# A change to a kernel

A Trainium2 kernel in raw Bass. Each change is traced through the code before it is run; then its result is given, and at the end why.

## The inputs

From the reference program:

~~~python
kernel_name = 'mk_xattn_ffn_d1_seqx_r4_1ec210'
~~~

The reference program's inputs, by name, type and shape:

~~~text
x: float32 [4, 512, 512]
ctx_512: float32 [4, 1601, 128]
L0_xattn_Wq: float32 [2048, 512]
L0_xattn_w_kc_q: float32 [16, 128, 384]
L0_xattn_w_kc_kv: float32 [16, 128, 128]
L0_xattn_W_qr: float32 [16, 384, 64]
L0_xattn_W_kr: float32 [16, 128, 64]
L0_xattn_Wo: float32 [512, 2048]
L0_ffn_router_w: float32 [512, 8]
L0_ffn_router_b: float32 [8]
L0_ffn_expert_w: float32 [8, 512, 512]
L0_ffn_expert_b: float32 [8, 512]
L0_ffn_proj_w: float32 [512, 512]
L0_ffn_proj_b: float32 [512]
L0_ffn_norm_w: float32 [512]
~~~

## The kernel

This version passes the check below. Parts that the changes do not touch are left out, as marked.

~~~python
from contextlib import ExitStack
import numpy as np
import concourse.bass as bass
from concourse import mybir
F32 = mybir.dt.float32
F32R = mybir.dt.float32r
U32 = mybir.dt.uint32
ACT = mybir.ActivationFunctionType
ALU = mybir.AluOpType
AX = mybir.AxisListType
P = 128
B, S, D = 4, 512, 512
L, C = 1601, 128
H, K, CQ, R = 16, 128, 384, 64
E = 8
LT = (L + P - 1) // P
LR = L - (LT - 1) * P
ST = S // P
KD = D // P
QT = CQ // P
CH = 402
CHUNKS = [(c * CH, min(CH, L + 1 - c * CH), min(CH, L - c * CH)) for c in range(4)]
GROUPS = [range(4 * g, min(4 * g + 4, LT)) for g in range(4)]
HW = S // 2
NT = B * ST
# ... lines 26 to 32 stand in the diff
    def __init__(self, h, n, p, fold, stored=None, next_batch=None):
        self.h, self.n, self.p, self.fold, self.stored, self.next_batch = h, n, p, fold, stored, next_batch
    def has(self, d):
        return self.h is None or 0 <= self.h + d < H
def heads_of(eng, b, step, first=True, last=True):
    n0 = b * H
    for h in (0, 1):
        step(Place(h, n0 + h, h % 2, first, stored=None if first else b))
    with eng.Fori(1, H // 2 - 1) as i:
        for p in (0, 1):
            step(Place(None, n0 + i * 2 + p, p, first))
    for h in range(H - 2, H + 1):
        step(Place(h, n0 + h, h % 2, first, next_batch=None if last else b + 1))
def batches(eng, step):
    step(0, True, False)
    with eng.Fori(1, B - 1) as b:
        step(b, False, False)
    step(B - 1, False, True)
def build(nc, x, kv, w_first, w_fold, w_score, router_w, router_b, expert_w, expert_b, proj_w,
          proj_b, norm_w, rope_q, rope_k, iota, out):
    with ExitStack() as ctx:
        sem = lambda name: ctx.enter_context(nc.semaphore(name))
        x1_dram = nc.dram_tensor("x1_scratch", (P, NT, D), F32).ap()
        fold_g = nc.dram_tensor("g_scratch", (H, P, CQ), F32).ap()
        fold_o = nc.dram_tensor("wo_scratch", (H, P, D), F32).ap()
        x1_stored = sem("x1_stored")
        with ExitStack() as mem:
            early = {name: mem.enter_context(nc.sbuf_tensor("early_" + name, shape, F32))
                     for name, shape in EARLY.items()}
        everyone = lambda v: v.rearrange("(a n) -> a n", a=1).broadcast_to([P, v.shape[0]])
# ... lines 63 to 81 stand in the diff
        kv_in = shared.enter_context(nc.sbuf_tensor("kv_in", [P, LT, C], F32))
    xnT = pair("xnT", [P, KD, S])
    wq = pair("wq", [P, D])
    wr = pair("wr", [P, 2 * CQ])
    qk = pair("qk", [P, S])
    qr = pair("qr", [P, QT, S])
    x_next = sb("x_next", [P, ST, D])
    trig_k = sb("trig_k", [P, 2, LT, C // 2])
    cos_q = sb("cos_q", [P, QT, S])
    sin_q = sb("sin_q", [P, QT, S])
    straight = sb("straight", [P, QT, S])
    turned_q = sb("turned_q", [P, QT, S])
    with ExitStack() as shared:
        fold_in = shared.enter_context(nc.sbuf_tensor("fold_in", [P, C + D], F32))
        score_in = shared.enter_context(nc.sbuf_tensor("score_in", [R, CQ + C], F32))
    xn = [sb(f"xn{p}", [P, D]) for p in (0, 1)]
    sb("fold_rest", [P, C + D + CQ + C - 2 * D])
    wq_in = sb("wq_in", [P, D])
    wr_in = sb("wr_in", [P, 2 * CQ])
    kvT = pair("kvT", [P, LT * P])
    kvl = pair("kvl", [P, LT, C])
    wo = pair("wo", [P, D])
    qc = [pair(f"qc{p}", [P, S]) for p in (0, 1)]
    ctxT = pair("ctxT", [P, S])
    e32 = [sb(f"e32_{p}", [P, L + 1]) for p in (0, 1)]
    x1 = sb("x1", [P, ST, D])
    wo_in = sb("wo_in", [P, D])
    ident = sb("ident", [P, P])
# ... lines 110 to 116 stand in the diff
    var = sb("var", [P, ST])
    std = sb("std", [P, ST])
    rstd = sb("rstd", [P, ST])
# ... lines 120 to 122 left out
    eT = [pair(f"eT{f}", [P, LT, HW]) for f in (0, 1)]
    psum = lambda name, shape: mem.enter_context(nc.psum_tensor(name, shape, F32))
# ... lines 125 to 128 left out
    tables_in, kv_loaded, x_in = sem("tables_in"), sem("kv_loaded"), sem("x_in")
    rotary_in = sem("rotary_in")
    score_loaded, fold_loaded = sem("score_loaded"), sem("fold_loaded")
    made_g, made_o, copied_g, copied_o = sem("made_g"), sem("made_o"), sem("copied_g"), sem("copied_o")
    g_stored, o_stored = sem("g_stored"), sem("o_stored")
    wq_loaded, wr_loaded, wo_loaded = sem("wq_loaded"), sem("wr_loaded"), sem("wo_loaded")
    ident_zero, ident_ready, pad_ready = sem("ident_zero"), sem("ident_ready"), sem("pad_ready")
    stat_made, var_ready, eps_added, std_ready, rstd_ready, xn_ready = (sem("stat_made"), sem("var_ready"),
        sem("eps_added"), sem("std_ready"), sem("rstd_ready"), sem("xn_ready"))
    kv_mult, kv_roped, kv_hi, kv_lo = sem("kv_mult"), sem("kv_roped"), sem("kv_hi"), sem("kv_lo")
    pro_turned, pro_hi, pro_lo = sem("pro_turned"), sem("pro_hi"), sem("pro_lo")
    wq_hi, wq_lo, wo_hi, wo_lo = sem("wq_hi"), sem("wq_lo"), sem("wo_hi"), sem("wo_lo")
    wr_hi, wr_lo = sem("wr_hi"), sem("wr_lo")
    scores_ready, max_part, nmax_ready = sem("scores_ready"), sem("max_part"), sem("nmax_ready")
    exp_done, sum_done, recip_done = sem("exp_done"), sem("sum_done"), sem("recip_done")
    e_turned, e_hi, e_lo = sem("e_turned"), sem("e_hi"), sem("e_lo")
    pv_done, ctx_hi, ctx_lo = sem("pv_done"), sem("ctx_hi"), sem("ctx_lo")
    qa_ready, qa_hi, qa_lo = sem("qa_ready"), sem("qa_hi"), sem("qa_lo")
    qb_ready, rope_mult, rope_sum = sem("qb_ready"), sem("rope_mult"), sem("rope_sum")
    rope_hi, rope_lo = sem("rope_hi"), sem("rope_lo")
    qc_ready, qc_hi, qc_lo = sem("qc_ready"), sem("qc_hi"), sem("qc_lo")
    op_ready, op_done = sem("op_ready"), sem("op_done")
    f32 = lambda ap: ap.bitcast(F32)
    with nc.Block() as block:
        @block.sync
        def _(sp):
            one = lambda t, h: t[bass.ds(h, 1)].rearrange("a p n -> (a p) n")
            def load_inputs(b, first):
                if not first:
                    sp.wait_ge(op_done, b * 64 - 60)
                sp.dma_start(x_next[:], x[bass.ds(b, 1)].rearrange("a (t p) d -> p (a t) d", p=P)).then_inc(x_in, 16)
# ... lines 160 to 162 left out
                kv_b = kv[bass.ds(b, 1)]
                sp.dma_start(kv_in[:, 0:LT - 1, :], kv_b[:, 0:(LT - 1) * P].rearrange("a (t p) c -> p (a t) c", p=P)).then_inc(kv_loaded, 16)
                sp.dma_start(kv_in[0:LR, LT - 1, :], kv_b[:, (LT - 1) * P:L].rearrange("a p c -> (a p) c")).then_inc(kv_loaded, 16)
            def load_weights(b, first, last):
                if first:
                    return load_and_fold()
                def load_query(h, free):
                    sp.wait_ge(wq_lo, free)
                    sp.dma_start(wq_in[:], one(w_first, h)[:, 0:D]).then_inc(wq_loaded, 16)
                def load_rotary(h, free):
                    sp.wait_ge(wr_lo, free)
                    sp.dma_start(wr_in[:, 0:CQ], one(w_first, h)[:, D:WQ]).then_inc(wr_loaded, 16)
                    sp.dma_start(wr_in[:, CQ:2 * CQ], one(fold_g, h)).then_inc(wr_loaded, 16)
                def load_out(h, free):
                    sp.wait_ge(wo_lo, free)
                    sp.dma_start(wo_in[:], one(fold_o, h)).then_inc(wo_loaded, 16)
# ... lines 179 to 199 left out
            def load_and_fold():
# ... lines 201 to 209 left out
                def load_fold(h):
                    sp.wait_ge(made_o, h)
                    sp.dma_start(fold_in[:], one(w_fold, h)).then_inc(fold_loaded, 16)
                def store_g(h):
                    sp.wait_ge(copied_g, h + 1)
                    sp.dma_start(one(fold_g, h), wr_in[:, CQ:2 * CQ]).then_inc(g_stored, 16)
                def store_o(h):
                    sp.wait_ge(copied_o, h + 1)
                    sp.dma_start(one(fold_o, h), wo_in[:]).then_inc(o_stored, 16)
                def place(n, has):
# ... lines 220 to 228 left out
                sp.dma_start(wq_in[:], one(w_first, 0)[:, 0:D]).then_inc(wq_loaded, 16)
                sp.dma_start(wr_in[:, 0:CQ], one(w_first, 0)[:, D:WQ]).then_inc(wr_loaded, 16)
                sp.wait_ge(pro_turned, 4)
                sp.dma_start(score_in[:], one(w_score, 0)).then_inc(score_loaded, 16)
                sp.dma_start(fold_in[:], one(w_fold, 0)).then_inc(fold_loaded, 16)
# ... lines 234 to 241 left out
                place(0, at(0))
                with sp.Fori(1, H - 3) as n:
                    place(n, lambda d: True)
                for h in range(H - 3, H):
                    place(h, at(h))
                load_inputs(1, False)
                store_o(H - 1)
            load_inputs(0, True)
            sp.dma_start(cos_q[:], rope_q[0]).then_inc(tables_in, 16)
# ... lines 251 to 258 stand in the diff
            pool.wait_ge(ident_zero, 1)
            nc.gpsimd.affine_select(out=ident[:], in_=ident[:], compare_op=ALU.not_equal, fill=1.0, base=0,
                                    pattern=[[-1, P]], channel_multiplier=1).then_inc(ident_ready, 1)
            def low(out, full, high):
                return nc.gpsimd.tensor_tensor(out, full, f32(high), ALU.subtract)
            def first_low(n):
                pool.wait_ge(wq_hi, n + 1)
                low(wq[1][:], wq_in[:], wq[0][:]).then_inc(wq_lo, 1)
            def rotary_low(n):
                pool.wait_ge(wr_hi, n + 1)
                low(wr[1][:], wr_in[:], wr[0][:]).then_inc(wr_lo, 1)
            def rope(n, m):
                pool.wait_ge(rope_mult, n * 3 + max(2, m + 1))
                nc.gpsimd.tensor_tensor(straight[:, m, :], straight[:, m, :], turned_q[:, m, :], ALU.add).then_inc(rope_sum, 1)
            def rope_low(n, m):
                pool.wait_ge(rope_hi, n * 3 + (m + 1))
                low(qr[1][:, m, :], straight[:, m, :], qr[0][:, m, :]).then_inc(rope_lo, 1)
            def head(at):
# ... lines 277 to 279 left out
                if at.has(-1):
                    pool.wait_ge(wo_hi, n)
                    low(wo[1][:], wo_in[:], wo[0][:]).then_inc(wo_lo, 1)
# ... lines 283 to 301 left out
        def _(pe):
            def split_product(out, w, xx, first, last):
# ... lines 304 to 317 stand in the diff
                    pe.wait_ge(qa_lo, n + 1)
                else:
# ... lines 320 to 322 left out
            def chain_c(n):
                pe.wait_ge(rope_mult, n * 3 + 3)
                for m in range(QT):
# ... lines 326 to 328 left out
                    mm = split_product(item_bank[:], w, [t[:, m, :] for t in qr], m == 0, m == QT - 1)
                mm.then_inc(qc_ready, 1)
            def scores(at, t, c):
# ... lines 332 to 334 left out
                if t > 0 or at.h != 0:
                    pe.wait_ge(exp_done, at.n * 16 + (4 * t + c - 3))
                q = [w[:, t * P:(t + 1) * P] for w in qc[at.p]]
                split_product(score_bank[:, c, 0:width], q, [k[:, lo:lo + width] for k in kvT], True, True).then_inc(scores_ready, 1)
            def turn(n, h, t, g, added=None):
                if g < 3:
                    last_key = min((GROUPS[g][-1] + 1) * P, L)
                    pe.wait_ge(exp_done, n * 16 + (4 * t + -(-last_key // CH)))
# ... lines 343 to 346 left out
                for i, lt in enumerate(GROUPS[g]):
                    rows = min(P, L - lt * P)
                    mm = nc.tensor.transpose(turn_bank[g % 2][0:rows, i, :], e32[t % 2][:, lt * P:lt * P + rows], ident[:])
                mm.then_inc(e_turned, 1)
            def fold_score(n, bank):
                pe.wait_ge(score_loaded, n * 16 + 16)
                for m in range(QT):
                    mm = nc.tensor.matmul(bank[:, m * P:(m + 1) * P], score_in[:, m * P:(m + 1) * P],
                                          score_in[:, CQ:CQ + C], start=True, stop=True)
                mm.then_inc(made_g, 1)
# ... lines 357 to 361 left out
            def context(n, half, part, first=False):
# ... lines 363 to 368 left out
                for lt in range(LT):
                    rows = min(P, L - lt * P)
                    mm = nc.tensor.matmul(out, kvl[kp][0:rows, lt, :], eT[half][ep][0:rows, lt, :],
                                          start=(part == 0 and lt == 0), stop=(part == 2 and lt == LT - 1))
                if part == 2:
                    mm.then_inc(pv_done, 1)
# ... lines 375 to 388 left out
            def outputs_before(n, t, bank, any_before):
                before, heads = (t - 1, 1) if t > 0 else (ST - 1, 2)
                those = [j for j in range(ST) if OUT_STAGE[j] == before and j % 2 == bank]
                return n * 4 + (those[-1] + 1 - heads * 4) if those and any_before else None
            def head(at):
                n = at.n
                for t in range(ST):
                    for c in range(4):
# ... lines 397 to 404 left out
                        if t == 0 and at.has(-1):
                            turn(n - 1, None, ST - 1, c, outputs_before(n, 0, c, at.has(-2)))
                    if t == 0:
                        if at.has(-1):
                            context(n - 1, 0, 2)
# ... lines 410 to 416 stand in the diff
                        if at.has(2) and at.fold:
                            pe.wait_ge(e_lo, n * 16 + 3)
# ... lines 419 to 442 left out
            def turn_inputs(b, first, g):
# ... lines 444 to 447 left out
                if g < 4:
                    pe.wait_ge(xn_ready, b * 4 + (g + 1))
                    for k in range(KD):
                        mm = nc.tensor.transpose(turn_bank[g % 2][:, k, :], xn[g % 2][:, k * P:(k + 1) * P], ident[:])
                else:
                    if g == 4:
                        pe.wait_ge(kv_roped, b * 2 + 2)
                    for i, lt in enumerate(GROUPS[g - 4]):
                        mm = nc.tensor.transpose(turn_bank[g % 2][:, i, :], kv_r[:, lt, :], ident[:])
                mm.then_inc(pro_turned, 1)
            def batch(b, first, last):
                n0 = b * H
# ... lines 460 to 466 stand in the diff
                for m in range(QT):
                    chain_b(n0, m)
# ... lines 469 to 478 left out
        def _(act):
            def hi(out, in_):
                return nc.scalar.activation(out, in_, ACT.Copy)
            def chain_hi(n, m):
                act.wait_ge(rope_sum, n * 3 + (m + 1))
                hi(qr[0][:, m, :], straight[:, m, :]).then_inc(rope_hi, 1)
            def turn_hi(n, h, t, g):
# ... lines 486 to 490 left out
                hi(eT[half][0][0:rows, 4 * g:4 * g + k, (t % 2) * P:(t % 2 + 1) * P], turn_bank[g % 2][0:rows, 0:k, :]).then_inc(e_hi, 1)
            def query_weights_hi(n, first=False):
                act.wait_ge(wq_loaded, n * 16 + 16)
                if not first:
                    act.wait_ge(qa_ready, n)
                hi(wq[0][:], wq_in[:]).then_inc(wq_hi, 1)
            def rotary_weights_hi(n, fold, first=False):
# ... lines 498 to 504 left out
                hi(wr[0][:], wr_in[:]).then_inc(wr_hi, 1)
# ... lines 506 to 563 left out
            def batch(b, first, last):
# ... lines 565 to 574 left out
                act.wait_ge(qa_ready, n0 + 1)
                hi(qk[0][:], item_bank[:]).then_inc(qa_hi, 1)
# ... lines 577 to 586 left out
                hi(kvl[0][:], kv_r[:]).then_inc(kv_hi, 1)
                act.wait_ge(qc_ready, n0 + 1)
                hi(qc[0][0][:], item_bank[:]).then_inc(qc_hi, 1)
# ... lines 590 to 594 left out
            act.dma_start(x1_dram[:, B * ST - ST:B * ST, :], x1[:]).then_inc(x1_stored, 16)
        @block.vector
        def _(dve):
            def low(out, full, high):
                return nc.vector.tensor_tensor(out, full, f32(high), ALU.subtract)
            def chain_rope(n, m, first=False):
# ... lines 601 to 603 left out
                nc.vector.tensor_tensor(straight[:, m, :], item_bank[:], cos_q[:, m, :], ALU.mult)
                if m < 2:
                    nc.vector.tensor_tensor(turned_q[:, 1 - m, :], item_bank[:], sin_q[:, m, :], ALU.mult).then_inc(rope_mult, 1)
                else:
                    nc.vector.tensor_tensor(turned_q[64:P, m, :], item_bank[0:64, :], sin_q[0:64, m, :], ALU.mult)
                    nc.vector.tensor_tensor(turned_q[0:64, m, :], item_bank[64:P, :], sin_q[64:P, m, :], ALU.mult).then_inc(rope_mult, 1)
            def turn_lo(n, t, g):
                dve.wait_ge(e_hi, n * 16 + (4 * t + g + 1))
                half, k = t // 2, len(GROUPS[g])
                rows = P if g < 3 else LR
# ... lines 614 to 624 stand in the diff
                    dve.wait_ge(wr_lo, n)
                    dve.wait_ge(g_stored, n * 16)
# ... lines 627 to 633 left out
            def context_lo(n, half):
                dve.wait_ge(ctx_hi, n * 2 + (half + 1))
                cols = slice(half * HW, (half + 1) * HW)
# ... lines 637 to 642 stand in the diff
                so_far = x_next if first else x1
                nc.vector.scalar_tensor_tensor(x1[:, j, :], out, recip[:, p, j:j + 1], so_far[:, j, :],
                                               ALU.mult, ALU.add).then_inc(op_done, 1)
            def norm_stats(b):
                dve.wait_ge(x_in, b * 16 + 16)
                for t in range(ST):
                    nc.vector.bn_stats(stats[:, t, :], x_next[:, t, :]).then_inc(stat_made, 1)
                dve.wait_ge(stat_made, b * 4 + 4)
                nc.vector.memset(rsum[:], 0.0)
                for t in range(ST):
                    nc.vector.bn_aggr(mv[:, t, :], stats[:, t, :]).then_inc(var_ready, 1)
                dve.wait_ge(var_ready, b * 4 + 4)
                nc.vector.tensor_scalar(var[:], mv[:, :, 1], LN_EPS, None, ALU.add).then_inc(eps_added, 1)
            def norm(b, t):
                if t == 0:
                    dve.wait_ge(std_ready, b + 1)
                    nc.vector.reciprocal(rstd[:], std[:]).then_inc(rstd_ready, 1)
# ... lines 660 to 662 left out
                nc.vector.tensor_scalar(xn[t % 2][:], x_next[:, t, :], mv[:, t, 0:1], rstd[:, t:t + 1],
                                        ALU.subtract, ALU.mult).then_inc(xn_ready, 1)
# ... lines 665 to 668 left out
            def rope_keys_products(b, first):
# ... lines 670 to 672 left out
                nc.vector.tensor_tensor(two(kv_t[:, :, 0:hc]), two(kv_in[:, :, hc:C]), trig(1, 0, fc), ALU.mult).then_inc(kv_mult, 1)
                nc.vector.tensor_tensor(two(kv_t[:, :, hc:C]), two(kv_in[:, :, 0:hc]), trig(1, fc, hc), ALU.mult).then_inc(kv_mult, 1)
                nc.vector.tensor_tensor(two(kv_r[:]), two(kv_in[:]), trig(0, 0, hc), ALU.mult).then_inc(kv_mult, 1)
            def rope_keys_sums(b):
                dve.wait_ge(kv_mult, b * 3 + 3)
                nc.vector.tensor_tensor(kv_r[:, :, 0:hc], kv_r[:, :, 0:hc], kv_t[:, :, 0:hc], ALU.subtract).then_inc(kv_roped, 1)
                nc.vector.tensor_tensor(kv_r[:, :, hc:C], kv_r[:, :, hc:C], kv_t[:, :, hc:C], ALU.add).then_inc(kv_roped, 1)
            def head(at):
                n = at.n
                for t in range(ST):
                    if t == 2 and at.has(-1):
                        context_lo(n - 1, 1)
                    for c, (_, _, width) in enumerate(CHUNKS):
                        if at.has(0):
                            dve.wait_ge(scores_ready, n * 16 + (4 * t + c + 1))
                            nc.vector.tensor_reduce(mx[:, c:c + 1], score_bank[:, c, 0:width], AX.X, ALU.max).then_inc(max_part, 1)
                        if t > 0 and at.has(0):
                            turn_lo(n, t - 1, c)
                        if t == 0 and at.has(-1):
                            turn_lo(n - 1, ST - 1, c)
# ... lines 693 to 702 stand in the diff
                            if at.fold:
                                copy_o(n - 1)
                        if at.has(1):
                            dve.wait_ge(qa_hi, n + 2)
                            low(qk[1][:], item_bank[:], qk[0][:]).then_inc(qa_lo, 1)
# ... lines 708 to 714 left out
                    if t == 2:
                        if at.has(1):
                            chain_rope(n + 1, 2)
                        if at.has(-1):
                            if at.h == 1 and at.stored is not None:
                                dve.wait_ge(x1_stored, at.stored * 16)
# ... lines 721 to 726 left out
                    if t == 3:
                        if at.has(1):
                            dve.wait_ge(qc_hi, n + 2)
                            low(qc[1 - at.p][1][:], item_bank[:], qc[1 - at.p][0][:]).then_inc(qc_lo, 1)
# ... lines 731 to 733 left out
                    if t == 0 and at.h == H - 1 and at.next_batch is not None:
                        dve.wait_ge(qa_ready, n + 1)
# ... lines 736 to 749 left out
            def first_rope(n, m):
                dve.wait_ge(rope_mult, n * 3 + max(2, m + 1))
                nc.vector.tensor_tensor(straight[:, m, :], straight[:, m, :], turned_q[:, m, :], ALU.add).then_inc(rope_sum, 1)
            def batch(b, first, last):
# ... lines 754 to 762 left out
                low(qk[1][:], item_bank[:], qk[0][:]).then_inc(qa_lo, 1)
# ... lines 764 to 777 left out
                low(qr[1][:, 2, :], straight[:, 2, :], qr[0][:, 2, :]).then_inc(rope_lo, 1)
                dve.wait_ge(qc_hi, n0 + 1)
                low(qc[0][1][:], item_bank[:], qc[0][0][:]).then_inc(qc_lo, 1)
# ... lines 781 to 783 left out
                low(kvl[1][:], kv_r[:], kvl[0][:]).then_inc(kv_lo, 1)
# ... lines 785 to 788 left out
            norm(0, 0)
            norm(0, 1)
# ... lines 791 to 797 stand in the diff
    with ExitStack() as whole:
        pw_in = whole.enter_context(nc.sbuf_tensor("pw_in", [P, KD, D], F32))
    pw_lo = sb("pw_lo", [P, KD, D], F32R)
# ... lines 801 to 807 stand in the diff
    ident = sb("ident2", [P, P])
    x_res, z, y = sb("x_res", [P, D]), sb("z", [P, D]), sb("y", [P, D])
    hid = [sb(f"hid{i}", [P, D]) for i in (0, 1)]
    z_res = [sb(f"z_res{p}", [P, D]) for p in (0, 1)]
    comb = [sb(f"comb{p}", [P, D]) for p in (0, 1)]
    small = sb("small", [P, 64])
    col = lambda i, n=1: small[:, i:i + n]
    stats, mv, var, std, rstd = col(0, 6), col(6, 2), col(8), col(9), col(10)
    ss, ms, rms, rrms = col(11), col(12), col(13), col(14)
    diff, ratio, den, w1, w2, idxf = col(15), col(16), col(17), col(18), col(19), col(20, 2)
    logits, top, hot1, hot2 = col(24, 8), col(32, 8), col(40, 8), col(48, 8)
    idx = sb("idx", [P, 8], U32)
    full_w = [sb(f"full_w{p}", [P, E]) for p in (0, 1)]
    psum = lambda name, shape: mem.enter_context(nc.psum_tensor(name, shape, F32))
    hid_bank = [psum(f"hid_bank{i}", [P, D]) for i in range(4)]
    comb_bank, z_bank = psum("comb_bank", [P, KD, P]), psum("z_bank", [P, KD, P])
    proj_bank, router_bank = psum("proj_bank", [P, D]), psum("router_bank", [P, D])
    names = """pw_in w_hi w_lo rw_hi rw_lo xn_in res_in res_ready id_zero id_ready
        z_stat z_mv z_var z_std z_rstd z_ready z_turned z_hi z_lo routed route_step diff_ready ratio_ready
# ... lines 827 to 843 stand in the diff
        @block.gpsimd
        def _(pool):
            nc.gpsimd.memset(ident[:], 0.0).then_inc(s["id_zero"], 1)
            pool.wait_ge(s["id_zero"], 1)
# ... lines 848 to 854 stand in the diff
                pool.wait_ge(s["fin_ready"], n + 1)
                pool.wait_ge(s["res_in"], n * 16 + 16)
                nc.gpsimd.tensor_tensor(y[:], y[:], x_res[:], ALU.add).then_inc(s["out_ready"], 1)
                pool.wait_ge(s["out_ready"], n + 1)
# ... lines 859 to 876 stand in the diff
        def _(pe):
            def split_product(out_ap, w, xx, first, last):
# ... lines 879 to 881 left out
            def turn(bank, src, done):
                for k in range(KD):
                    mm = nc.tensor.transpose(bank[:, k, :], src[:, k * P:(k + 1) * P], ident[:])
                mm.then_inc(done, 1)
            def over_width(bank, w, x_of, done):
                for k in range(KD):
                    mm = split_product(bank, [t[:, k, :] for t in w], x_of(k), k == 0, k == KD - 1)
                mm.then_inc(done, 1)
            def turn_z(n):
                pe.wait_ge(s["z_ready"], n + 1)
# ... lines 892 to 898 stand in the diff
                    if at.has(0):
                        if at.h == 0:
                            pe.wait_ge(s["w_lo"], e + 1)
                        if at.h != 0 or e >= 4:
                            pe.wait_ge(s["hid_added"], n * E + (e - 3))
                        over_width(hid_bank[e % 4][:], zT[p], lambda k: [t[:, e * KD + k, :] for t in ew], s["hid_ready"])
                    if e == 2 and at.has(-1):
                        pe.wait_ge(s["comb_step"], n * E)
# ... lines 907 to 909 left out
                    if e == 4 and at.has(-1):
                        if at.h == 1:
                            pe.wait_ge(s["w_lo"], E + 1)
                        pe.wait_ge(s["comb_lo"], n)
                        over_width(proj_bank[:], combT, lambda k: [t[:, k, :] for t in pw], s["projected"])
# ... lines 915 to 918 left out
            pe.wait_ge(s["rw_lo"], 1)
# ... lines 920 to 922 left out
        def _(act):
            def hi(out_ap, in_):
                return nc.scalar.activation(out_ap, in_, ACT.Copy)
            def z_root(n):
                act.wait_ge(s["z_var"], n + 1)
                nc.scalar.activation(std, var, ACT.Sqrt).then_inc(s["z_std"], 1)
            def z_high(n, p):
                act.wait_ge(s["z_turned"], n + 1)
                hi(zT[p][0][:], z_bank[:]).then_inc(s["z_hi"], 1)
            def ratio_of(n):
                act.wait_ge(s["diff_ready"], n + 1)
                nc.scalar.activation(ratio, diff, ACT.Exp).then_inc(s["ratio_ready"], 1)
            def tile(at):
                n, p = at.n, at.p
                for e in range(E):
                    if at.has(0):
                        act.wait_ge(s["hid_added"], n * E + (e + 1))
# ... lines 940 to 945 stand in the diff
                    if e == 4 and at.has(1):
                        z_high(n + 1, 1 - p)
# ... lines 948 to 950 left out
                    if e == 6 and at.has(1):
                        ratio_of(n + 1)
                    if e == 6 and at.has(-1):
                        act.wait_ge(s["ms_ready"], n)
                        nc.scalar.activation(rms, ms, ACT.Sqrt).then_inc(s["rms_ready"], 1)
# ... lines 956 to 974 stand in the diff
        def _(dve):
            def low(out_ap, full, high):
                return nc.vector.tensor_tensor(out_ap, full, f32(high), ALU.subtract)
            def z_stats(n):
                if not (isinstance(n, int) and n == 0):
                    dve.wait_ge(s["xn_in"], n * 16)
                nc.vector.bn_stats(stats, x_norm[:]).then_inc(s["z_stat"], 1)
                dve.wait_ge(s["z_stat"], n + 1)
                nc.vector.memset(col(56), 0.0)
                nc.vector.bn_aggr(mv, stats).then_inc(s["z_mv"], 1)
                dve.wait_ge(s["z_mv"], n + 1)
                nc.vector.tensor_scalar(var, small[:, 7:8], LN_EPS, None, ALU.add).then_inc(s["z_var"], 1)
            def z_norm(n):
                dve.wait_ge(s["z_std"], n + 1)
                nc.vector.reciprocal(rstd, std).then_inc(s["z_rstd"], 1)
# ... lines 990 to 992 left out
                nc.vector.tensor_scalar(z[:], x_norm[:], small[:, 6:7], rstd, ALU.subtract, ALU.mult).then_inc(s["z_ready"], 1)
            def z_low(n, p):
                dve.wait_ge(s["z_hi"], n + 1)
                low(zT[p][1][:], z_bank[:], zT[p][0][:]).then_inc(s["z_lo"], 1)
# ... lines 997 to 1021 stand in the diff
                dve.wait_ge(s["act_done"], n * E + (e + 1))
                w = full_w[p][:, e:e + 1]
                if e == 0:
                    dve.wait_ge(s["weights_ready"], n + 1)
                    nc.vector.tensor_scalar(comb[p][:], hid[0][:], w, None, ALU.mult).then_inc(s["comb_step"], 1)
                else:
                    dve.wait_ge(s["comb_step"], n * E + e)
                    nc.vector.scalar_tensor_tensor(comb[p][:], hid[e % 2][:], w, comb[p][:], ALU.mult, ALU.add).then_inc(s["comb_step"], 1)
            def tile(at):
                n, p = at.n, at.p
                for e in range(E):
                    if at.has(0):
                        dve.wait_ge(s["hid_ready"], n * E + (e + 1))
                        if at.h != 0 or e >= 2:
                            dve.wait_ge(s["comb_step"], n * E + (e - 1))
                        nc.vector.tensor_tensor(hid[e % 2][:], hid_bank[e % 4][:], eb[:, e, :], ALU.add).then_inc(s["hid_added"], 1)
                        if e >= 1:
# ... lines 1039 to 1044 stand in the diff
                        dve.wait_ge(s["comb_hi"], n)
                        low(combT[1][:], comb_bank[:], combT[0][:]).then_inc(s["comb_lo"], 1)
                    if e == 4 and at.has(1):
                        z_low(n + 1, 1 - p)
                    if e == 5 and at.has(-1):
# ... lines 1050 to 1053 left out
                        nc.vector.tensor_tensor(y[:], proj_bank[:], z_res[1 - p][:], ALU.add).then_inc(s["y_ready"], 1)
                    if e == 6 and at.has(-1):
                        dve.wait_ge(s["squared"], n)
                        nc.vector.tensor_scalar(ms, ss, 1.0 / D, RMS_EPS, ALU.mult, ALU.add).then_inc(s["ms_ready"], 1)
                    if e == 5 and at.has(2):
                        z_stats(n + 2)
# ... lines 1060 to 1063 left out
                    if e == 7 and at.has(-1):
                        dve.wait_ge(s["rms_ready"], n)
                        nc.vector.reciprocal(rrms, rms).then_inc(s["rrms_ready"], 1)
                        dve.wait_ge(s["rrms_ready"], n)
                        nc.vector.scalar_tensor_tensor(y[:], y[:], rrms, nw[:], ALU.mult, ALU.mult).then_inc(s["fin_ready"], 1)
                if at.has(0):
                    combine(at, E - 1)
            def weights_low(e):
# ... lines 1072 to 1083 stand in the diff
            heads_of(dve, 0, tile)
def _rope(length, dim):
    inv = np.float32(1.0) / np.float32(10000.0) ** (np.arange(0, dim, 2, dtype=np.float32) / np.float32(dim))
    f = np.arange(length, dtype=np.float32)[:, None] * inv[None, :].astype(np.float32)
    return np.repeat(np.sin(f), 2, axis=-1), np.repeat(np.cos(f), 2, axis=-1)
def _layout(inputs):
    a = {k: np.asarray(v) for k, v in inputs.items()}
    order = np.r_[0:128, 192:320, 128:192, 320:384]
    wq = a["L0_xattn_Wq"].reshape(H, K, KD, P).transpose(0, 3, 2, 1).reshape(H, P, D)
# ... lines 1093 to 1105 left out
    ew = a["L0_ffn_expert_w"].reshape(E, KD, P, D).transpose(0, 2, 1, 3)
    pw = a["L0_ffn_proj_w"].reshape(KD, P, D).transpose(1, 0, 2)
    rw = a["L0_ffn_router_w"].reshape(KD, P, E).transpose(1, 0, 2)
# ... lines 1109 to 1113 left out
def kernel(**inputs):
# ... lines 1115 to 1118 left out
    args = [nc.dram_tensor(k, v.shape, mybir.dt.from_np(v.dtype), kind="ExternalInput").ap()
            for k, v in arrays.items()]
    args.append(nc.dram_tensor("out_dram", (B, S, D), F32, kind="ExternalOutput").ap())
    build(nc, *args)
    return _run(nc, [arrays], core_ids=[0]).results[0]["out_dram"]
~~~

## The check

Each version is built for the chip and then run in the instruction-level simulator with its race detector on. The run must end, and the outputs must be finite and agree with the reference within bounds. A version can fail by a data race, a semaphore race, a deadlock, NaN or inf, wrong values, a read of memory that it has not written, or a refusal by the build. The simulator fills memory that was never written with NaN and refuses most reads of bytes that still belong to an earlier tile. The race detector takes semaphore waits and drains, with what follows from them, as order. Queue order serves between TensorE's matmuls and transposes, except in the row-tile case below; on another engine it does not order a compute instruction's write after an earlier compute instruction's read, whatever the distance. It also counts as data races, when nothing orders them, two engines on one PSUM bank and 32-partition quadrant, reads included; two matmuls from different row tiles of one tiling mode into one bank and quadrant; and two Pool instructions in which different Q7 cores both read or both write the same 16 partitions, the cores being counted from each operand's start partition. A wait on an engine's compute instruction covers its earlier compute instructions. Most reads of SBUF or PSUM bytes last written under another tensor's name are refused, padding included.

## Change 1, to the kernel above

~~~diff
--- before.py
+++ after.py
@@ -26,7 +26,6 @@
 LN_EPS, RMS_EPS = 1e-5, 1e-6
 WQ = D + CQ
 OUT_STAGE = (2, 2, 3, 3)
-AK = 2
 EARLY = {"ew": [P, E * KD, D], "eb": [P, E, D], "pb": [P, D], "nw": [P, D], "x_norm": [P, D],
          "rw_in": [P, KD, E], "rb": [P, E], "lane": [P, E]}
 class Place:
@@ -63,19 +62,22 @@
         expert_inputs = [(early["x_norm"][:], x1_dram[:, 0, :]), (early["rw_in"][:], router_w),
                          (early["lane"][:], iota), (early["rb"][:], everyone(router_b)),
                          (early["pb"][:], everyone(proj_b)), (early["nw"][:], everyone(norm_w))]
+        experts_in = sem("experts_in")
+        weights_in = [sem(f"expert_weights_in{e}") for e in range(E)]
         for e in range(E):
-            expert_inputs.append((early["ew"][:, e * KD:(e + 1) * KD, :], expert_w[e]))
             expert_inputs.append((early["eb"][:, e, :], everyone(expert_b[e])))
-        experts_in = sem("experts_in")
+        expert_inputs = [(place, src, experts_in) for place, src in expert_inputs]
+        for e in range(E):
+            expert_inputs.append((early["ew"][:, e * KD:(e + 1) * KD, :], expert_w[e], weights_in[e]))
         with ExitStack() as mem:
             attention(nc, mem, sem, x, kv, w_first, w_fold, w_score, fold_g, fold_o, rope_q, rope_k,
-                      x1_dram, x1_stored, expert_inputs, experts_in)
+                      x1_dram, x1_stored, expert_inputs)
         with ExitStack() as mem:
             kept = [mem.enter_context(nc.sbuf_tensor("kept_" + name, shape, F32R if name == "ew" else F32))
                     for name, shape in EARLY.items()]
-            experts(nc, mem, sem, x1_dram, x1_stored, early, kept[0], experts_in, proj_w, out)
+            experts(nc, mem, sem, x1_dram, x1_stored, early, kept[0], experts_in, weights_in, proj_w, out)
 def attention(nc, mem, sem, x, kv, w_first, w_fold, w_score, fold_g, fold_o, rope_q, rope_k, x1_dram,
-              x1_stored, expert_inputs, experts_in):
+              x1_stored, expert_inputs):
     sb = lambda name, shape, dt=F32: mem.enter_context(nc.sbuf_tensor(name, shape, dt))
     pair = lambda name, shape: (sb(name + "_hi", shape, F32R), sb(name + "_lo", shape, F32R))
     with ExitStack() as shared:
@@ -110,7 +112,7 @@
     mx = sb("mx", [P, 4])
     nmax = sb("nmax", [P, 2, ST])
     sums = sb("sums", [P, 2, ST, 4])
-    rsum = sb("rsum", [P, 1])
+    rsum = sb("rsum", [P, ST])
     recip = sb("recip", [P, 2, ST])
     stats = sb("stats", [P, ST, 6])
     mv = sb("mv", [P, ST, 2])
@@ -251,8 +253,8 @@
             sp.dma_start(sin_q[:], rope_q[1]).then_inc(tables_in, 16)
             batches(sp, load_weights)
             sp.wait_ge(qc_lo, B * H)
-            for place, src in expert_inputs:
-                sp.dma_start(place, src).then_inc(experts_in, 16)
+            for place, src, arrived in expert_inputs:
+                sp.dma_start(place, src).then_inc(arrived, 16)
         @block.gpsimd
         def _(pool):
             nc.gpsimd.memset(ident[:], 0.0).then_inc(ident_zero, 1)
@@ -304,14 +306,12 @@
                 nc.tensor.matmul(out, w[0], xx[0], start=first, stop=False)
                 nc.tensor.matmul(out, w[0], xx[1], start=False, stop=False)
                 return nc.tensor.matmul(out, w[1], xx[0], start=False, stop=last)
-            def chain_a(n, part):
-                if part[0] == 0:
-                    pe.wait_ge(wq_lo, n + 1)
-                for k in part:
+            def chain_a(n):
+                pe.wait_ge(wq_lo, n + 1)
+                for k in range(KD):
                     w = [t[:, k * P:(k + 1) * P] for t in wq]
                     mm = split_product(item_bank[:], w, [t[:, k, :] for t in xnT], k == 0, k == KD - 1)
-                if part[-1] == KD - 1:
-                    mm.then_inc(qa_ready, 1)
+                mm.then_inc(qa_ready, 1)
             def chain_b(n, m):
                 if m == 0:
                     pe.wait_ge(wr_lo, n + 1)
@@ -410,7 +410,7 @@
                             if at.fold:
                                 fold_output(n - 1)
                         if at.has(1):
-                            chain_a(n + 1, range(0, KD))
+                            chain_a(n + 1)
                     if t == 1:
                         if at.has(1):
                             chain_b(n + 1, 0)
@@ -460,7 +460,7 @@
                 for g in range(4):
                     turn_inputs(b, first, g)
                 pe.wait_ge(pro_lo, b * 8 + 4)
-                chain_a(n0, range(KD))
+                chain_a(n0)
                 if first:
                     fold_score(0, ctx_bank)
                 turn_inputs(b, first, 4)
@@ -614,11 +614,11 @@
                 cols = slice((t % 2) * P, (t % 2 + 1) * P)
                 low(eT[half][1][0:rows, 4 * g:4 * g + k, cols], turn_bank[g % 2][0:rows, 0:k, :],
                     eT[half][0][0:rows, 4 * g:4 * g + k, cols]).then_inc(e_lo, 1)
-            def reciprocal(n, p, t):
-                dve.wait_ge(exp_done, n * 16 + (4 * t + 4))
-                nc.vector.tensor_reduce(rsum[:], sums[:, p, t, :], AX.X, ALU.add).then_inc(sum_done, 1)
-                dve.wait_ge(sum_done, n * 4 + (t + 1))
-                nc.vector.reciprocal(recip[:, p, t:t + 1], rsum[:]).then_inc(recip_done, 1)
+            def reciprocal(n, p):
+                dve.wait_ge(exp_done, n * 16 + 16)
+                nc.vector.tensor_reduce(rsum[:], sums[:, p], AX.X, ALU.add).then_inc(sum_done, 1)
+                dve.wait_ge(sum_done, n + 1)
+                nc.vector.reciprocal(recip[:, p], rsum[:]).then_inc(recip_done, 1)
             def copy_g(n, bank):
                 dve.wait_ge(made_g, n + 1)
                 if not (isinstance(n, int) and n == 0):
@@ -637,6 +637,8 @@
                 low(ctxT[1][:, cols], ctx_bank[:, cols], ctxT[0][:, cols]).then_inc(ctx_lo, 1)
             def add_output(n, p, j, first):
                 dve.wait_ge(op_ready, n * 4 + (j + 1))
+                if j == 0:
+                    dve.wait_ge(recip_done, n + 1)
                 if not first:
                     dve.wait_ge(op_done, n * 4 + (j - 3))
                 out = turn_bank[j % 2][:].rearrange("p k c -> p (k c)")
@@ -693,10 +695,8 @@
                     if at.has(0):
                         dve.wait_ge(max_part, n * 16 + (4 * t + 4))
                         nc.vector.tensor_reduce(nmax[:, at.p, t:t + 1], mx[:], AX.X, ALU.max, negate=True).then_inc(nmax_ready, 1)
-                    if t > 0 and at.has(0):
-                        reciprocal(n, at.p, t - 1)
-                    if t == 0 and at.has(-1):
-                        reciprocal(n - 1, 1 - at.p, ST - 1)
+                    if t == 1 and at.has(-1):
+                        reciprocal(n - 1, 1 - at.p)
                     if t == 0:
                         if at.has(-1):
                             context_lo(n - 1, 0)
@@ -791,7 +791,7 @@
             dve.wait_ge(rotary_in, 16)
             rope_keys_products(0, True)
             batches(dve, batch)
-def experts(nc, mem, sem, x1_dram, x1_stored, early, ew_lo, experts_in, proj_w, out):
+def experts(nc, mem, sem, x1_dram, x1_stored, early, ew_lo, experts_in, weights_in, proj_w, out):
     sb = lambda name, shape, dt=F32: mem.enter_context(nc.sbuf_tensor(name, shape, dt))
     pair = lambda name, shape: (sb(name + "_hi", shape, F32R), sb(name + "_lo", shape, F32R))
     ew = (sb("ew_hi", [P, E * KD, D], F32R), ew_lo)
@@ -801,7 +801,7 @@
     pw = (sb("pw_hi", [P, KD, D], F32R), pw_lo)
     whole_weights = lambda e: pw_in[:] if e == E else early["ew"][:, e * KD:(e + 1) * KD, :]
     split_weights = lambda e: tuple(w[:] for w in pw) if e == E else tuple(w[:, e * KD:(e + 1) * KD, :] for w in ew)
-    rw = pair("rw", [P, KD, E])
+    rw = sb("rw", [P, KD, 2, E], F32R)
     zT = [pair(f"zT{p}", [P, KD, P]) for p in (0, 1)]
     combT = pair("combT", [P, KD, P])
     eb, pb, nw, rb, rw_in, lane, x_norm = (early[name] for name in ("eb", "pb", "nw", "rb", "rw_in", "lane", "x_norm"))
@@ -827,17 +827,16 @@
         weights_ready hid_ready hid_added act_done comb_step comb_turned comb_hi comb_lo projected
         y_ready squared ms_ready rms_ready rrms_ready fin_ready out_ready out_stored""".split()
     s = {name: sem("x_" + name) for name in names}
-    EARLY_DMAS = 16 * (6 + 2 * E)
+    EARLY_DMAS = 16 * (6 + E)
     f32 = lambda ap: ap.bitcast(F32)
     with nc.Block() as block:
         @block.sync
         def _(sp):
-            x1_rows = x1_dram
             sp.wait_ge(x1_stored, 16 * B)
             sp.dma_start(pw_in[:], proj_w).then_inc(s["pw_in"], 16)
             def load_norm(n):
                 sp.wait_ge(s["z_ready"], n)
-                sp.dma_start(x_norm[:], x1_rows[:, bass.ds(n, 1)].rearrange("p a d -> p (a d)")).then_inc(s["xn_in"], 16)
+                sp.dma_start(x_norm[:], x1_dram[:, bass.ds(n, 1)].rearrange("p a d -> p (a d)")).then_inc(s["xn_in"], 16)
             load_norm(1)
             with sp.Fori(2, NT) as n:
                 load_norm(n)
@@ -848,7 +847,6 @@
             nc.gpsimd.affine_select(out=ident[:], in_=ident[:], compare_op=ALU.not_equal, fill=1.0, base=0,
                                     pattern=[[-1, P]], channel_multiplier=1).then_inc(s["id_ready"], 1)
             pool.wait_ge(experts_in, EARLY_DMAS)
-            x1_rows = x1_dram
             out_rows = out.rearrange("b s d -> (b s) d").rearrange("(n p) d -> p n d", p=P)
             one = lambda v, n: v[:, bass.ds(n, 1)].rearrange("p a d -> p (a d)")
             def store(n):
@@ -859,18 +857,18 @@
                 pool.dma_start(one(out_rows, n), y[:]).then_inc(s["out_stored"], 16)
             pool.wait_ge(s["z_ready"], 1)
             nc.gpsimd.tensor_tensor(z_res[0][:], z[:], pb[:], ALU.add).then_inc(s["res_ready"], 1)
-            pool.dma_start(x_res[:], x1_rows[:, 0, :]).then_inc(s["res_in"], 16)
+            pool.dma_start(x_res[:], x1_dram[:, 0, :]).then_inc(s["res_in"], 16)
             pool.wait_ge(s["z_ready"], 2)
             nc.gpsimd.tensor_tensor(z_res[1][:], z[:], pb[:], ALU.add).then_inc(s["res_ready"], 1)
             with pool.Fori(0, NT // 2 - 1) as i:
                 for p in (0, 1):
                     n = i * 2 + p
                     store(n)
-                    pool.dma_start(x_res[:], one(x1_rows, n + 1)).then_inc(s["res_in"], 16)
+                    pool.dma_start(x_res[:], one(x1_dram, n + 1)).then_inc(s["res_in"], 16)
                     pool.wait_ge(s["z_ready"], n + 3)
                     nc.gpsimd.tensor_tensor(z_res[p][:], z[:], pb[:], ALU.add).then_inc(s["res_ready"], 1)
             store(NT - 2)
-            pool.dma_start(x_res[:], x1_rows[:, NT - 1, :]).then_inc(s["res_in"], 16)
+            pool.dma_start(x_res[:], x1_dram[:, NT - 1, :]).then_inc(s["res_in"], 16)
             store(NT - 1)
             pool.wait_ge(s["out_stored"], 16 * NT)
         @block.tensor
@@ -892,7 +890,12 @@
                 turn(z_bank, z, s["z_turned"])
             def route(n, p):
                 pe.wait_ge(s["z_lo"], n + 1)
-                over_width(router_bank[:, 0:E], zT[p], lambda k: [t[:, k, :] for t in rw], s["routed"])
+                for k in range(KD):
+                    nc.tensor.matmul(router_bank[:, 0:2 * E], zT[p][0][:, k, :], rw[:, k].rearrange("p a e -> p (a e)"),
+                                     start=k == 0, stop=False)
+                    mm = nc.tensor.matmul(router_bank[:, 0:E], zT[p][1][:, k, :], rw[:, k, 0, :],
+                                          start=False, stop=k == KD - 1)
+                mm.then_inc(s["routed"], 1)
             def tile(at):
                 n, p = at.n, at.p
                 for e in range(E):
@@ -940,6 +943,8 @@
                         nc.scalar.activation(hid[e % 2][:], hid[e % 2][:], ACT.Silu).then_inc(s["act_done"], 1)
                         if at.h == 0 and e + 3 <= E:
                             weights_high(e + 3)
+                        if at.h == 0 and e == 1:
+                            z_root(1)
                     if e == 2 and at.has(-1):
                         act.wait_ge(s["comb_turned"], n)
                         hi(combT[0][:], comb_bank[:]).then_inc(s["comb_hi"], 1)
@@ -956,19 +961,15 @@
                     if e == 6 and at.has(2):
                         z_root(n + 2)
             def weights_high(e):
-                if e == 0:
-                    act.wait_ge(experts_in, EARLY_DMAS)
-                if e == E:
-                    act.wait_ge(s["pw_in"], 16)
+                act.wait_ge(s["pw_in"] if e == E else weights_in[e], 16)
                 hi(split_weights(e)[0], whole_weights(e)).then_inc(s["w_hi"], 1)
             act.wait_ge(experts_in, EARLY_DMAS)
-            hi(rw[0][:], rw_in[:]).then_inc(s["rw_hi"], 1)
+            hi(rw[:, :, 0, :], rw_in[:]).then_inc(s["rw_hi"], 1)
             z_root(0)
             z_high(0, 0)
             weights_high(0)
+            ratio_of(0)
             weights_high(1)
-            z_root(1)
-            ratio_of(0)
             weights_high(2)
             heads_of(act, 0, tile)
         @block.vector
@@ -997,25 +998,26 @@
             def pick(n):
                 def step(i, ins):
                     ins.then_inc(s["route_step"], 1)
-                    dve.wait_ge(s["route_step"], n * 9 + (i + 1))
+                    dve.wait_ge(s["route_step"], n * 10 + (i + 1))
                 dve.wait_ge(s["routed"], n + 1)
-                step(0, nc.vector.tensor_tensor(logits, router_bank[:, 0:E], rb[:], ALU.add))
+                step(0, nc.vector.tensor_tensor(logits, router_bank[:, E:2 * E], rb[:], ALU.add))
+                step(1, nc.vector.tensor_tensor(logits, router_bank[:, 0:E], logits, ALU.add))
                 nc.vector.memset(col(57), 0.0)
-                step(1, nc.vector.max(top, logits))
+                step(2, nc.vector.max(top, logits))
                 nc.vector.tensor_tensor(diff, small[:, 33:34], small[:, 32:33], ALU.subtract).then_inc(s["diff_ready"], 1)
-                step(2, nc.vector.max_index(idx[:], top, logits))
-                step(3, nc.vector.tensor_copy(idxf, idx[:, 0:2]))
+                step(3, nc.vector.max_index(idx[:], top, logits))
+                step(4, nc.vector.tensor_copy(idxf, idx[:, 0:2]))
                 nc.vector.tensor_scalar(hot1, lane[:], small[:, 20:21], None, ALU.is_equal)
-                step(4, nc.vector.tensor_scalar(hot2, lane[:], small[:, 21:22], None, ALU.is_equal))
+                step(5, nc.vector.tensor_scalar(hot2, lane[:], small[:, 21:22], None, ALU.is_equal))
             def weigh(n, p):
                 def step(i, ins):
                     ins.then_inc(s["route_step"], 1)
-                    dve.wait_ge(s["route_step"], n * 9 + (i + 1))
+                    dve.wait_ge(s["route_step"], n * 10 + (i + 1))
                 dve.wait_ge(s["ratio_ready"], n + 1)
-                step(5, nc.vector.tensor_scalar(den, ratio, 1.0, None, ALU.add))
-                step(6, nc.vector.reciprocal(w1, den))
-                step(7, nc.vector.tensor_tensor(w2, ratio, w1, ALU.mult))
-                step(8, nc.vector.tensor_scalar(hot1, hot1, w1, None, ALU.mult))
+                step(6, nc.vector.tensor_scalar(den, ratio, 1.0, None, ALU.add))
+                step(7, nc.vector.reciprocal(w1, den))
+                step(8, nc.vector.tensor_tensor(w2, ratio, w1, ALU.mult))
+                step(9, nc.vector.tensor_scalar(hot1, hot1, w1, None, ALU.mult))
                 nc.vector.scalar_tensor_tensor(full_w[p][:], hot2, w2, hot1, ALU.mult, ALU.add).then_inc(s["weights_ready"], 1)
             def combine(at, e):
                 n, p = at.n, at.p
@@ -1039,6 +1041,8 @@
                             combine(at, e - 1)
                         if at.h == 0 and e + 2 <= E:
                             weights_low(e + 2)
+                        if at.h == 0 and e == 1:
+                            z_stats(1)
                     if e == 2 and at.has(1):
                         z_norm(n + 1)
                     if e == 2 and at.has(-1):
@@ -1072,12 +1076,11 @@
                 dve.wait_ge(s["w_hi"], e + 1)
                 low(split_weights(e)[1], whole_weights(e), split_weights(e)[0]).then_inc(s["w_lo"], 1)
             dve.wait_ge(s["rw_hi"], 1)
-            low(rw[1][:], rw_in[:], rw[0][:]).then_inc(s["rw_lo"], 1)
+            low(rw[:, :, 1, :], rw_in[:], rw[:, :, 0, :]).then_inc(s["rw_lo"], 1)
             z_stats(0)
             z_norm(0)
             z_low(0, 0)
             weights_low(0)
-            z_stats(1)
             pick(0)
             weigh(0, 0)
             weights_low(1)
~~~

### Trace

1. Diff in order.
   - `AK` is dropped.
   - Expert inputs become triples. `experts_in` now counts the 6 small inputs and 8 `eb` slices. Each `ew` slice gets its own `weights_in[e]`.
   - `rsum` grows from [P,1] to [P,ST].
   - The sync loop increments `arrived`.
   - `chain_a` loses its `part` argument.
   - `reciprocal` runs once per head over `sums[:, p]`, `rsum` and `recip[:, p]`. `sum_done` and `recip_done` count 1 per head.
   - `add_output` waits for `recip_done` at j=0.
   - `rw` becomes one F32R tensor [P,KD,2,E].
   - `EARLY_DMAS` becomes 16*(6+E), and the `x1_rows` aliases go.
   - `route` uses 16 columns of `router_bank`.
   - `z_root(1)` and `z_stats(1)` move into tile 0 at e=1, and `ratio_of(0)` moves earlier.
   - `weights_high` waits per expert, and `pick`/`weigh` take 10 steps.

2. Input counts. `expert_inputs` starts with x_norm, rw_in, lane, rb, pb and nw, which is 6. The first loop adds 8 `eb` entries, so 14 DMAs give 224, equal to 16*(6+8). Waiting for the full total is safe with shared increments. Each `weights_in[e]` has one DMA and one wait value, 16. The Trainium skill warns that only the full count means landed, and both forms wait for the full count. The eight added semaphores leave the total near 120, below the 256 on the core, of which some are reserved.

3. Who orders the readers of the early tensors? Act does `act.wait_ge(experts_in, EARLY_DMAS)` before the write to `rw`. Vector waits `rw_hi` 1 before reading `rw_in`, and so before `x_norm`, `rb`, `lane` and `eb`. Pool has its own wait. Act reads `early["ew"]` slice e after `weights_in[e]`. Vector's `weights_low(e)` waits `w_hi` e+1, which follows that read, so its write of the kept slice over the early slice is ordered. The names match: slice e is read as early_ew before kept_ew writes those bytes.

4. Shapes of `reciprocal`. `sums[:, p]` is [P,4,4], and a reduction over X gives [P,4], the shape of `rsum[:]`. `recip[:, p]` is [P,4]. `rsum` grows by 12 bytes, so no space sum is called for.

5. Counts of `reciprocal`. Place h=0 has no predecessor. At h=1, t=1, `reciprocal(0, 0)` waits exp_done 16, then sum_done 1. In the middle, n=9 handles head 8 with exp_done 144 and sum_done 9. The tail h=16 has p=0, so it calls with parity 1, which is head 15's, and waits exp_done 256 and sum_done 16. Batch 1 continues at n=17 with head 16 and sum_done 17. `add_output(n-1)` first runs at t=2 by `OUT_STAGE`, after t=1, and waits recip_done n, which that head has reached.

6. Can Act overwrite `sums` before the later reduction? Head m uses slot m%2, and its reduction is issued in head m+1 at t=1. The next writer is head m+2. Its exponent needs the bias `nmax`, signalled by `nmax_ready` from a Vector instruction issued after the reduction. The Act wait itself is in left-out lines, but the diff does not alter it. WAR on `rsum`: `reciprocal(n)` waits exp_done n*16+16, which rests on nmax (n,3), issued after `reciprocal(n-1)`. The same chain covers `add_output(n-2)` reading the `recip` slot. The `rsum` memset in `norm_stats` stands behind the `stat_made` wait, which covers earlier Vector reads.

7. Do the removed waits leave another hazard? The old `sum_done` wait also stood between the nmax read of `mx` and the next stage's write of `mx`. Now the next write waits scores_ready for (t+1,0). PE's `scores` waits `exp_done` n*16+4(t+1)-3 = n*16+4t+1, and that exponent follows nmax t. At t=0, h≠0, the value n*16-3 is the first exponent of t=3 in the previous head. This closes through PE and Act. At h=0 the tail and batch prologue have waits of their own, such as `stat_made` and `qa_hi`.

8. `chain_a` emits the same twelve matmuls as `range(0, KD)` did, with the wait and increment unconditional. Both printed calls are changed. `AK` has no printed use.

9. `rw` writes: Act writes `[:, :, 0, :]`, then Vector reads it after `rw_hi` and writes `[:, :, 1, :]`. `rw[:, k]` is contiguous over 16 elements, so the rearrange is legal. PE's `pe.wait_ge(s["rw_lo"], 1)` precedes the routes, and the low write follows `rw_hi`.

10. `route` arithmetic. k=0 starts on columns 0:16, which clears the bank bits and sets those 16. The second matmul adds zT_lo·rw_hi to 0:8. At k=1..3 both halves accumulate. Columns 0:8 hold hi·hi + lo·hi, and 8:16 hold hi·lo. Their sum is the same three products as before. Is it harmful that the last matmul on 8:16 has stop=False? The Trainium skill's PSUM page says that `last_mm` acts like 0x0 and has no observable effect. The final matmul is issued last on PE, so `routed` covers both halves.

11. `pick` reads 8:16 plus `rb` into `logits`, waits, then adds 0:8 to `logits`. Each instruction has one PSUM input and one SBUF input, which is legal. The in-place add is elementwise. Steps 0..5 and 6..9 make 10, so tile 1 starts at 10 and waits 11. The bank is rewritten by `route(n+1)` only after z_lo n+2, a Vector instruction issued after `pick(n)`, so both reads are covered and no bank conflict arises.

12. Startup order. Act: high(0), ratio_of(0), high(1), high(2). Vector: low(0), pick(0), weigh(0), low(1). `ratio_of(0)` needs `pick(0)`, which needs w_hi 1 and `routed`. Route needs z_lo 1. None of these needs high(1) among the printed lines, so there is no cycle.

13. Tile 0, e=1. Vector does hid_added 2, combine 0 (act_done 1), low(3) (w_hi 4, issued by Act at e=0), then `z_stats(1)` waiting xn_in 16. Sync loads that after z_ready 1. Act at e=1 does Silu, high(4), then `z_root(1)` waiting z_var 2. Vector never needs that root before `z_norm(1)` at e=2. Combine 1 needs act_done 2 and low(4) needs w_hi 5, both issued ahead of the root. The z_std order is roots 0, 1, 2.

14. Shared columns in that move. `mv` is rewritten after xn_in 16, and `x_norm` by the load that raises it, both behind z_ready 1, so tile 0's last reads are over. `var` is rewritten after Act's read, by z_norm(0)'s z_std wait. `std` is rewritten after z_var 2, a later Vector instruction than the reciprocal that read it.

15. No fault remains in the printed lines. The riskiest new accesses are the once-per-head `sums` read, closed by exp_done n*16+16 and the later nmax_ready, and the lost wait between the `mx` uses, closed by PE's exp_done wait in `scores`. The open stop flag on columns 8:16 is a small leftover risk. The forecast is that the version passes.

Verdict before the run: it passes the check (chance of passing: 86 in 100).

### Result

The version passed the check.

## Why change 1 passed

A near version failed with a data race:

~~~text
RaceCondition: Single-core race (core 0)
READ(recip) without proper synchronization with prior op WRITE(recip) which is DVE instruction #926, but this READ is only synchronized with DVE instructions through #925.
Prior Instruction I-10159 : DVE Reciprocal wait:S[sum_done]>=16 out=[dt.float32@recip_set+4:[[8, 128], [1, 4]]] in=[dt.float32@rsum_set:[[4, 128], [1, 4]]] 
[cut]
~~~

From that version to this one (the hunks that bear on the fault; 8 others are left out):

~~~diff
--- before.py
+++ after.py
@@ -144,5 +143,5 @@
     wr_hi, wr_lo = sem("wr_hi"), sem("wr_lo")
     scores_ready, max_part, nmax_ready = sem("scores_ready"), sem("max_part"), sem("nmax_ready")
-    exp_done, sum_done = sem("exp_done"), sem("sum_done")
+    exp_done, sum_done, recip_done = sem("exp_done"), sem("sum_done"), sem("recip_done")
     e_turned, e_hi, e_lo = sem("e_turned"), sem("e_hi"), sem("e_lo")
     pv_done, ctx_hi, ctx_lo = sem("pv_done"), sem("ctx_hi"), sem("ctx_lo")
@@ -622,5 +619,5 @@
                 nc.vector.tensor_reduce(rsum[:], sums[:, p], AX.X, ALU.add).then_inc(sum_done, 1)
                 dve.wait_ge(sum_done, n + 1)
-                nc.vector.reciprocal(recip[:, p], rsum[:])
+                nc.vector.reciprocal(recip[:, p], rsum[:]).then_inc(recip_done, 1)
             def copy_g(n, bank):
                 dve.wait_ge(made_g, n + 1)
@@ -641,4 +638,6 @@
             def add_output(n, p, j, first):
                 dve.wait_ge(op_ready, n * 4 + (j + 1))
+                if j == 0:
+                    dve.wait_ge(recip_done, n + 1)
                 if not first:
                     dve.wait_ge(op_done, n * 4 + (j - 3))
~~~

The easiest place to break is the read of `recip[:, p, j:j + 1]` in `add_output`. The change moves the reciprocal to `t == 1` of the next place, after `context_lo(n - 1, 0)`. The near version ended it with `nc.vector.reciprocal(recip[:, p], rsum[:])`, with no increment, and `add_output` waited only on `op_ready` and, when not `first`, on `op_done`, which at `j == 0` counts only outputs of the head before.

Its message names the reciprocal with `sum_done>=16`, which is head 15, slot 1 (`recip_set+4`), as DVE #926, while the read is covered only through #925. The reader is likely `add_output` for head 15. In that place `at.has(0)` and `at.has(1)` are false, so few Vector instructions follow whose increments could carry #926.

In this version `recip_done` rises on the reciprocal and `dve.wait_ge(recip_done, n + 1)` stands at `j == 0`; it covers the later j too. For head 15 the wait is 16, met by its own reciprocal.

The kernel before the change issued the last reciprocal at `t == 0`, just before `context_lo(n - 1, 0)`. Its `ctx_lo` increment likely reached the read through PE and `op_ready`; those waits are left out.

The deciding rule comes from the check: waits and drains count as order. The Trainium skill's VectorE page agrees that a same-engine read after write needs a semaphore. It also says one intervening Vector op removed the staleness; whether the near version reads stale data on a chip is not run.

The trace in hindsight. The forecast was right. Step 5 came nearest: it matched `sum_done` 16 for the tail with `add_output` waiting `recip_done` n, reached by that head. It did not say that this wait is what orders the read of `recip`, and step 15 ranked `sums` and `mx` as riskiest instead. The recounts hold: 224, 144, 256, 16, and 10 route steps. Steps 5, 6, 11 and 12 rest partly on left-out lines: the calls of `add_output`, Act's `nmax_ready` wait, and the calls of `pick` and `route`. The pass settles, for the simulator, the doubt over the `mx` overwrite and the open stop flag on columns 8:16.

To carry over. When a producer on VectorE is moved later past an instruction whose increment used to carry it to a reader on the same engine, check the last, drained place of the loop for a wait that covers the producer itself.
